# A change to a kernel

A Trainium2 kernel in raw Bass. Each change is traced through the code before it is run; then its result is given, and at the end why.

## The inputs

The reference program's inputs, by name, type and shape:

~~~text
L0_attn_x: float32 [4, 1024, 512]
L0_attn_wq: float32 [512, 512]
L0_attn_wk: float32 [512, 128]
L0_attn_wv: float32 [512, 128]
L0_attn_wo: float32 [512, 512]
L0_attn_gq: float32 [1, 4, 128]
L0_attn_gk: float32 [1, 128]
L0_ffn_gate_w: float32 [32, 512]
L0_ffn_bias: float32 [32]
L0_ffn_w_gate: float32 [32, 256, 512]
L0_ffn_w_up: float32 [32, 256, 512]
L0_ffn_w_down: float32 [32, 512, 256]
L0_ffn_sg: float32 [256, 512]
L0_ffn_su: float32 [256, 512]
L0_ffn_sd: float32 [512, 256]
~~~

## The kernel

This version passes the check below. Parts that the changes do not touch are left out, as marked.

~~~python
from contextlib import ExitStack
import numpy as np
import concourse.bass as bass
from concourse import mybir
F32 = mybir.dt.float32
F32R = mybir.dt.float32r
BF16 = mybir.dt.bfloat16
I32 = mybir.dt.int32
U32 = mybir.dt.uint32
ALU = mybir.AluOpType
ACT = mybir.ActivationFunctionType
AX = mybir.AxisListType
P = 128
B, SEQ, D = 4, 1024, 512
TOK = B * SEQ
NT = TOK // P
KB = D // P
E, TOPK, FF = 32, 6, 256
FB = FF // P
CAP = 192
# ... lines 21 to 25 left out
GTOK = GT * P
# ... lines 27 to 45 left out
def split_products(pe, out, hi_lo_weights, hi_lo_moving, first, last):
    wh, wl = hi_lo_weights
    mh, ml = hi_lo_moving
    pe.matmul(out, wh, mh, start=first, stop=False)
    pe.matmul(out, wh, ml, start=False, stop=False)
    return pe.matmul(out, wl, mh, start=False, stop=last)
class Kept:
    pass
def own_semaphore(nc, k, name):
    k.ffn_semaphores.append(nc.alloc_semaphore(name=name))
    return k.ffn_semaphores[-1]
def allocate_kept(nc, ctx):
    k = Kept()
    k.ffn_semaphores = []
    def sb(name, shape, dt):
        return ctx.enter_context(nc.sbuf_tensor(name, shape, dt))
# ... lines 62 to 76 left out
def setup(nc, a, k, htab, accs):
    with ExitStack() as ctx:
        sb = lambda name, shape, dt: ctx.enter_context(nc.sbuf_tensor(name, shape, dt))
        sem = lambda name: ctx.enter_context(nc.semaphore(name))
# ... lines 81 to 88 left out
        with nc.Block() as block:
# ... lines 90 to 109 left out
            def _(act):
# ... lines 111 to 113 left out
                act.activation(k.router[:, :, 0, :], raw_router[:, :, :], ACT.Copy).then_inc(hi_ready, 1)
# ... lines 115 to 118 left out
                act.activation(k.shared_hi[:, 0:WGU], raw_shared[:, 0:WGU], ACT.Copy).then_inc(hi_ready, 1)
                act.wait_ge(loaded["shared_down"], 16)
                act.activation(k.shared_hi[:, WGU:], raw_shared[:, WGU:], ACT.Copy).then_inc(hi_ready, 1)
# ... lines 122 to 128 left out
def dense_ffn(nc, a, k, n, src, acc, htab, logits, ht_hi, ht_lo):
    with ExitStack() as ctx:
        sb = lambda name, shape, dt: ctx.enter_context(nc.sbuf_tensor(f"{name}{n}", shape, dt))
        pb = lambda name: ctx.enter_context(nc.psum_tensor(f"{name}{n}", [P, 512], F32))
        sem = lambda name: own_semaphore(nc, k, f"{name}{n}")
# ... lines 134 to 140 left out
        silu = [sb(f"d_silu{b}_", [P, GTOK], F32) for b in range(FB)]
        inter = [sb(f"d_inter{b}_", [P, GTOK], F32) for b in range(FB)]
# ... lines 143 to 145 left out
        ps_gate = [pb(f"d_ps_gate{b}_") for b in range(FB)]
        ps_up = [pb(f"d_ps_up{b}_") for b in range(FB)]
# ... lines 148 to 154 left out
        y_stored = [sem(f"d_y_stored{u}_") for u in range(2)]
# ... lines 156 to 158 left out
        gu_ready, silu_ready, mul_ready = sem("d_gu_ready"), sem("d_silu_ready"), sem("d_mul_ready")
# ... lines 160 to 172 left out
        with nc.Block() as block:
            @block.sync
            def _(sp):
                def load(g, u, m):
                    sp.dma_start(x[u][:, 2 * m:2 * m + 2, :], half(src, g, m)).then_inc(x_loaded[u][m], 16)
                for u in range(2):
                    sp.sem_inc(h_stored[u], 16)
                    sp.sem_inc(y_stored[u], 16)
# ... lines 181 to 192 left out
                def body(i, u, load_last=False):
# ... lines 194 to 203 left out
                    sp.dma_start(group(acc, g), y[u][:, :, :]).then_inc(y_stored[u], 16)
# ... lines 205 to 211 left out
                for u in range(2):
                    sp.wait_ge(h_stored[u], 16 * (G // 2 + 1))
                    sp.wait_ge(y_stored[u], 16 * ((GA + 1 - u) // 2 + 1))
# ... lines 215 to 225 left out
            def _(act):
# ... lines 227 to 229 left out
                def turn(g, u, late=False):
                    for c in range(KB):
                        act.wait_ge(t_ready, 4 * g + c + 1)
                        act.activation(ht_hi[u][:, c, :], t_bank(c, late)[:, :], ACT.Copy).then_inc(t_hi, 1)
                    act.wait_ge(lg_ready, g + 1)
                    act.activation(lg_t[:, :], lg_banks(late)[0][0:3 * E, :], ACT.Copy).then_inc(lg_out, 1)
                def inner(g, u, b):
                    act.wait_ge(gu_ready, 2 * g + b + 1)
                    act.activation(silu[b][:, :], ps_gate[b][:, :], ACT.Silu).then_inc(silu_ready, 1)
                    act.wait_ge(mul_ready, 2 * g + b + 1 + 2)
                    act.activation(in_hi[u][:, b, :], inter[b][:, :], ACT.Copy).then_inc(ihi_ready, 1)
# ... lines 241 to 257 left out
            def _(dve):
                dve.sem_inc(t_lo, 2)
                dve.sem_inc(mul_ready, 2)
                dve.sem_inc(y_done, 2)
# ... lines 262 to 286 left out
                def take_logits(g, late=False):
                    dve.wait_ge(lg_turned, g + 1)
                    dve.tensor_scalar(logits[:, bass.ds(g * GT, GT), :],
                                      lg_banks(late)[1][:, 0:GT * 3 * E].rearrange("p (j c) -> p j c", j=GT)[:, :, 0:2 * E],
                                      1.0, None, ALU.mult).then_inc(lg_taken, 1)
                def inner(g, u, b):
                    dve.wait_ge(silu_ready, 2 * g + b + 1)
                    dve.tensor_tensor(inter[b][:, :], silu[b][:, :], ps_up[b][:, :], ALU.mult)
                    dve.drain()
                    dve.tensor_scalar(inter[b][:, :], inter[b][:, :], SWIGLU_LIMIT, -SWIGLU_LIMIT,
                                      ALU.min, ALU.max).then_inc(mul_ready, 1)
# ... lines 298 to 300 left out
                def body(i, u):
# ... lines 302 to 307 left out
                    dve.wait_ge(y_stored[u], 16 * i + 16)
                    if n == 0:
                        dve.wait_ge(att_split, 2 + u)
                    def add_residual(j):
                        dve.wait_ge(d_ready, 4 * g + j + 1)
                        dve.scalar_tensor_tensor(y[u][:, j, :], d_bank[j][:, :], 0.5, x[u][:, j, :],
                                                 ALU.mult, ALU.add).then_inc(y_done, 1)
# ... lines 315 to 338 left out
            def _(pe):
# ... lines 340 to 346 left out
                def router(g, u, late=False):
                    pe.wait_ge(t_lo, 4 * g + 4 + 2)
                    for c in range(KB):
                        for part, ht in enumerate((ht_hi, ht_lo)):
                            got = pe.matmul(lg_banks(late)[0][0:3 * E, :], k.router[:, c, :, :].rearrange("p s e -> p (s e)"),
                                            ht[u][:, c, :], start=(c == 0 and part == 0),
                                            stop=(c == KB - 1 and part == 1))
# ... lines 354 to 360 left out
                def gate_up(g, u, b):
                    pe.wait_ge(mul_ready, 2 * g + b + 1)
                    for n_, (bank, at) in enumerate(((ps_gate[b], b * P), (ps_up[b], FF + b * P))):
                        if b == 0:
                            pe.wait_ge(y_done, 4 * g + n_ + 1)
                        for c in range(KB):
                            got = split_products(pe, bank[:, :], (gu_hi[:, c, at:at + P], gu_lo[:, c, at:at + P]),
                                                 (ht_hi[u][:, c, :], ht_lo[u][:, c, :]), c == 0, c == KB - 1)
                    got.then_inc(gu_ready, 1)
                def down(g, u, j, b):
                    pe.wait_ge(ilo_ready, 2 * g + b + 1)
                    tok = slice(j * P, (j + 1) * P)
                    got = split_products(pe, d_bank[j][:, :], (in_hi[u][:, b, tok], in_lo[u][:, b, tok]),
                                         (dn_hi[:, b, :], dn_lo[:, b, :]), b == 0, b == FB - 1)
                    if b == FB - 1:
# ... lines 376 to 393 left out
                for c in range(KB):
# ... lines 395 to 401 left out
                pe.wait_ge(mul_ready, FB * GA + 2)
                pe.wait_ge(y_done, 4 * GA + 2)
                pe.wait_ge(lg_taken, GA + 1)
                for g in range(GA + 1, G):
                    pe.wait_ge(h_ready, g + 1)
                    for c in range(KB):
# ... lines 408 to 413 left out
def route(nc, a, k, n, src, acc, htab, logits, ht_hi, ht_lo, slots, raw, w_loaded, y_stored):
    with ExitStack() as ctx:
        sb = lambda name, shape, dt: ctx.enter_context(nc.sbuf_tensor(f"{name}{n}", shape, dt))
        pb = lambda name: ctx.enter_context(nc.psum_tensor(f"{name}{n}", [P, 512], F32))
        sem = lambda name: own_semaphore(nc, k, f"{name}{n}")
# ... lines 419 to 447 left out
        ps_cum = [pb(f"r_ps_cum{i}_") for i in range(2)]
        ps_tot = [pb(f"r_ps_tot{i}_") for i in range(2)]
        ps_tab = pb("r_ps_tab")
        xs = [sb(f"r_xs{u}_", [P, GT, D], F32) for u in range(2)]
        silu, inter = sb("r_silu", [P, GTOK], F32), sb("r_inter", [P, GTOK], F32)
        raw_a = silu[:, 0:SA * E].rearrange("p (s e) -> p s e", e=E)
        raw_b = inter[:, :].rearrange("p (s e) -> p s e", e=E)
        in_hi, in_lo = sb("r_in_hi", [P, FB, GTOK], F32R), sb("r_in_lo", [P, FB, GTOK], F32R)
        ps_gate, ps_up = pb("r_ps_gate"), pb("r_ps_up")
        gu_banks = lambda g, b: {(GA, 1): ps_cum, (GA + 2, 1): ps_tot}.get((g, b), (ps_gate, ps_up))
        d_bank = lambda g, j: (ps_gate, ps_up, ps_tot[0], ps_tot[1])[j] if g == GA + 2 else ps_down[j % 2]
        ps_down = [pb("r_ps_down"), ps_tab]
        gu_hi = k.shared_hi[:, 0:WGU].rearrange("p (k c) -> p k c", k=KB)
        gu_lo = k.shared_lo[:, 0:WGU].rearrange("p (k c) -> p k c", k=KB)
        dn_hi = k.shared_hi[:, WGU:].rearrange("p (k c) -> p k c", k=FB)
        dn_lo = k.shared_lo[:, WGU:].rearrange("p (k c) -> p k c", k=FB)
        group = lambda ap, g: ap[g * GTOK:(g + 1) * GTOK, :].rearrange("(j p) d -> p j d", p=P)
        x_loaded = [sem(f"r_x_loaded{u}_") for u in range(2)]
        gu_ready, silu_ready, mul_ready = sem("r_gu_ready"), sem("r_silu_ready"), sem("r_mul_ready")
# ... lines 467 to 480 left out
        with nc.Block() as block:
            @block.sync
            def _(sp):
# ... lines 484 to 490 left out
                def store(g):
                    sp.wait_ge(y_done, 4 * (g - GA) + 4)
                    sp.dma_start(group(acc, g), xs[(g - GA) % 2][:, :, :]).then_inc(y_stored[(g - GA) % 2], 16)
                for u, g in ((HT_OF[GA], GA), (HT_OF[GA + 1], GA + 1)):
                    sp.wait_ge(gu_ready, FB * (g - GA) + FB)
                    sp.dma_start(raw[u][:, :], a["w_experts"][u, :, :]).then_inc(w_loaded[u], 16)
                    if g == GA:
                        store(GA)
                        sp.wait_ge(y_stored[0], 16)
# ... lines 500 to 507 left out
            def _(act):
# ... lines 509 to 514 left out
                def inner(g, b):
                    at = FB * (g - GA) + b
                    act.wait_ge(gu_ready, at + 1)
                    act.activation(silu[:, :], gu_banks(g, b)[0][:, :], ACT.Silu).then_inc(silu_ready, 1)
                    act.wait_ge(mul_ready, at + 1)
                    act.activation(in_hi[:, b, :], inter[:, :], ACT.Copy).then_inc(ihi_ready, 1)
                act.wait_ge(loaded, 16 * 10)
                act.activation(iota_a[:, :, :], raw_a, ACT.Copy)
                act.activation(iota_b[:, :, :], raw_b, ACT.Copy).then_inc(iotas, 1)
# ... lines 524 to 532 left out
                with act.Fori(0, NT // HOTS) as i:
                    for u in range(HOTS):
                        act.wait_ge(hots, HOTS * i + u + 1)
                        act.wait_ge(tabbed, HOTS * i + u + 1)
                        act.activation(tile_a[u][:, :, :, :], hot_a[u][:, :, :, :], ACT.Copy,
                                       scale=tile_id[:, bass.ds(HOTS * i + u, 1)]).then_inc(ida, 1)
            @block.gpsimd
            def _(pool):
                pool.memset(no_slots[:, :], 0.0).then_inc(zeroed, 1)
                def split_inner(g, b):
                    pool.wait_ge(ihi_ready, FB * (g - GA) + b + 1)
                    pool.tensor_tensor(in_lo[:, b, :], inter[:, :], in_hi[:, b, :].bitcast(F32),
# ... lines 545 to 548 left out
                pool.tensor_tensor(t1[:, :, :], score[:, :, :], mask[:, :, :], ALU.mult).then_inc(weighed, 1)
# ... lines 550 to 552 left out
                pool.tensor_tensor(t1[:, :, :], t1[:, :, :], per_token(per_tok[:, :]), ALU.mult).then_inc(w_done, 1)
# ... lines 554 to 556 left out
                with pool.Fori(0, NT // HOTS) as i:
                    for u in range(HOTS):
                        pool.wait_ge(hots, HOTS * i + u + 1)
                        pool.wait_ge(tabbed, HOTS * i + u + 1)
                        pool.sem_inc(seen, 1)
                        pool.tensor_scalar(part_a[u][:, :, :, :], hot_a[u][:, :, :, :], part_id[:, :], 1.0,
                                           ALU.mult, ALU.mult).then_inc(idt, 1)
            @block.vector
            def _(dve):
                def inner(g, b):
                    at = FB * (g - GA) + b
                    dve.wait_ge(silu_ready, at + 1)
                    if at:
                        dve.wait_ge(ilo_ready, at)
                    dve.tensor_tensor(inter[:, :], silu[:, :], gu_banks(g, b)[1][:, :], ALU.mult)
                    dve.drain()
                    dve.tensor_scalar(inter[:, :], inter[:, :], SWIGLU_LIMIT, -SWIGLU_LIMIT,
                                      ALU.min, ALU.max).then_inc(mul_ready, 1)
                def add_residual(g, j):
# ... lines 576 to 578 left out
                    dve.scalar_tensor_tensor(xs[u][:, j, :], d_bank(g, j)[:, :], 0.5, xs[u][:, j, :],
                                             ALU.mult, ALU.add).then_inc(y_done, 1)
                dve.tensor_tensor(t1[:, :, :], logits[:, :, 0:E], logits[:, :, E:2 * E], ALU.add).then_inc(lg_sum, 1)
                dve.wait_ge(exp_done, 1)
                dve.tensor_scalar(t5[:, :, :], t3[:, :, :], 1.0 / 3.0, -0.5, ALU.mult, ALU.add)
# ... lines 584 to 586 left out
                dve.tensor_tensor(t2[:, :, :], t5[:, :, :], t3[:, :, :], ALU.mult)
                dve.drain()
                dve.scalar_tensor_tensor(t5[:, :, :], t2[:, :, :], 1.0, t3[:, :, :], ALU.add, ALU.mult)
# ... lines 590 to 593 left out
                dve.scalar_tensor_tensor(t5[:, :, :], t1[:, :, :], 0.0, t4[:, :, :], ALU.max, ALU.add).then_inc(sp_done, 1)
# ... lines 595 to 597 left out
                dve.tensor_tensor(t1[:, :, :], score[:, :, :],
                                  bias[:, :].rearrange("p (o e) -> p o e", o=1).to_broadcast(wide), ALU.add)
# ... lines 600 to 609 left out
                dve.tensor_reduce(per_tok[:, :], t2[:, :, :], AX.X, ALU.add)
                dve.tensor_tensor_scan(flat(t4), flat(seg), flat(t3), 0.0, ALU.mult, ALU.add)
# ... lines 612 to 614 left out
                dve.tensor_tensor(t5[:, :, :], t4[:, :, :], per_token(per_tok[:, :]), ALU.add)
                add_residual(GA, 2)
                dve.drain()
                dve.scalar_tensor_tensor(t4[:, :, :], t5[:, :, :], float(TOPK), t3[:, :, :], ALU.is_le, ALU.mult)
                add_residual(GA, 3)
                dve.drain()
                dve.tensor_tensor(mask[:, :, :], t4[:, :, :], t2[:, :, :], ALU.add).then_inc(mask_done, 1)
# ... lines 622 to 631 left out
                dve.tensor_tensor_scan(flat(t3), flat(seg), flat(t2), 0.0, ALU.mult, ALU.add)
# ... lines 633 to 637 left out
                for i in range(2):
                    dve.tensor_tensor(t5[:, i * NT // 2:(i + 1) * NT // 2, :],
                                      ps_cum[i][:, :].rearrange("p (t e) -> p t e", e=E),
                                      by_expert(t4)[:, :, i * NT // 2:(i + 1) * NT // 2].rearrange("p e t -> p t e"),
                                      ALU.add)
                dve.drain()
                dve.scalar_tensor_tensor(t2[:, :, :], t5[:, :, :], float(CAP), mask[:, :, :], ALU.is_le, ALU.mult)
                dve.wait_ge(weighed, 1)
                dve.tensor_reduce(per_tok[:, :], t1[:, :, :], AX.X, ALU.add)
                dve.drain()
                dve.reciprocal(top8[:, :, 0:1].rearrange("p t o -> p (t o)"), per_tok[:, :])
                dve.scalar_tensor_tensor(t3[:, :, :], t5[:, :, :], -1.0 - NO_SLOT, t2[:, :, :], ALU.add, ALU.mult)
                dve.drain()
                dve.tensor_scalar(per_tok[:, :], top8[:, :, 0:1].rearrange("p t o -> p (t o)"), ROUTE_SCALE * 0.5, None,
                                  ALU.mult).then_inc(inverted, 1)
# ... lines 653 to 656 left out
                dve.tensor_scalar(code, flat(t3), NO_SLOT, None, ALU.add)
# ... lines 658 to 679 left out
                for g in range(E // EG):
                    dve.tensor_tensor(picked[:, g, :, :],
                                      ps_tab[0:SA * EG, g * EG * SB_:(g + 1) * EG * SB_].rearrange("p (s e) -> p s e", e=EG),
                                      diag[:, :, :], ALU.mult)
                dve.drain()
                for g in range(E // EG):
                    dve.tensor_reduce(table[:, g, :], picked[:, g, :, :], AX.X, ALU.add)
                dve.drain()
                dve.tensor_scalar(table2[:, :, :], table[:, :, :], float(DUMP), None, ALU.add).then_inc(tab_done, 1)
# ... lines 689 to 691 left out
                dve.tensor_tensor(by_group[:, :, :, :].rearrange("p g a e -> p g (a e)"),
# ... lines 693 to 695 left out
                                  ALU.mult).then_inc(grouped, 1)
# ... lines 697 to 701 left out
                dve.tensor_scalar(off[:, :], idx[:, :], float(DUMP), dump[:, :], ALU.is_ge, ALU.mult)
# ... lines 703 to 705 left out
                dve.tensor_tensor(slots[:, 0:2 * E].rearrange("s (e h) -> s h e", h=2), in_halves(idx), in_halves(off), ALU.add)
            @block.tensor
            def _(pe):
                pe.wait_ge(zeroed, 1)
                def gate_up(g, b):
                    at = FB * (g - GA) + b
                    if (g, b) == (GA + 2, 1):
                        pe.wait_ge(tot_read, 1)
                    elif at > 1:
                        pe.wait_ge(mul_ready, 1 if at == 2 else at)
                    for bank, col in zip(gu_banks(g, b), (b * P, FF + b * P)):
                        for c in range(KB):
                            got = split_products(pe, bank[:, :], (gu_hi[:, c, col:col + P], gu_lo[:, c, col:col + P]),
                                                 (ht_hi[HT_OF[g]][:, c, :], ht_lo[HT_OF[g]][:, c, :]), c == 0, c == KB - 1)
                    got.then_inc(gu_ready, 1)
                def down(g, j):
# ... lines 722 to 724 left out
                    pe.wait_ge(ilo_ready, FB * (g - GA) + FB)
                    tok = slice(j * P, (j + 1) * P)
                    for b in range(FB):
                        got = split_products(pe, d_bank(g, j)[:, :], (in_hi[:, b, tok], in_lo[:, b, tok]),
                                             (dn_hi[:, b, :], dn_lo[:, b, :]), b == 0, b == FB - 1)
# ... lines 730 to 736 left out
                pe.wait_ge(mul_ready, 2)
                pe.wait_ge(mask_done, 1)
                for i in range(2):
                    cols = flat(mask)[:, i * 512:(i + 1) * 512]
                    pe.matmul(ps_cum[i][:, :], k.upto_bf[:, :], cols, start=True, stop=True)
                    got = pe.matmul(ps_tot[i][:, :], k.ones_bf[:, :], cols, start=True, stop=True)
                got.then_inc(counted, 1)
                pe.sem_inc(tabbed, HOTS)
# ... lines 745 to 781 left out
def routed_experts(nc, a, k, n, htab, acc, slots, raw, w_loaded, y_stored):
    with ExitStack() as ctx:
        sb = lambda name, shape, dt: ctx.enter_context(nc.sbuf_tensor(f"{name}{n}", shape, dt))
        pb = lambda name: ctx.enter_context(nc.psum_tensor(f"{name}{n}", [P, 512], F32))
        sem = lambda name: own_semaphore(nc, k, f"{name}{n}")
        TC = 2 * CAP
        THIRD = WALL // 3
        w_hi = [sb(f"e_w_hi{u}_", [P, WALL], F32R) for u in range(2)]
        w_lo = [sb(f"e_w_lo{u}_", [P, WALL], F32R) for u in range(2)]
        gather_idx = [sb(f"e_gather_idx{u}_", [HALF, 2], U32) for u in range(2)]
        add_idx = [sb(f"e_add_idx{u}_", [HALF, 2], U32) for u in range(2)]
# ... lines 793 to 816 stand in the diff
            def _(sp):
                with sp.Fori(0, E // 2 - 1) as i:
                    for u in range(2):
                        e = 2 * i + u
                        sp.wait_ge(lo_ready, 3 * e + 3)
                        sp.dma_start(raw[u][:, :], a["w_experts"][bass.ds(e + 2, 1), :, :].rearrange("o p c -> p (o c)")).then_inc(w_loaded[u], 16)
            @block.gpsimd
            def _(pool):
                pool.sem_inc(y_free, 2)
                def gather(u):
                    for q in range(2):
                        pool.indirect_dma_start(xg[u][q][:, :], None, htab,
                                                bass.IndirectOffsetOnAxis(ap=gather_idx[u][:, q:q + 1], axis=0)).then_inc(gathered[u], 16)
                def scatter(i, u, first=False):
                    e = 2 * i + u
                    pool.wait_ge(y_ready, 2 * e + 2 + 2)
                    if not first:
                        pool.wait_ge(added, 32 * e)
                        pool.sem_inc(y_free, 1)
                    pool.sem_inc(seen, 1)
                    for q in range(2):
                        pool.indirect_dma_start(acc, bass.IndirectOffsetOnAxis(ap=add_idx[u][:, q:q + 1], axis=0),
                                                y[u][q][:, :], None, compute_op=ALU.add).then_inc(added, 16)
                def gather_next(i, u):
                    pool.wait_ge(col_done, 2 * i + u + 1)
                    pool.sem_inc(seen, 1)
# ... lines 843 to 850 left out
                pool.wait_ge(y_stored[0], 16 * 2)
                pool.wait_ge(y_stored[1], 16)
# ... lines 853 to 863 left out
                pool.wait_ge(added, 32 * E)
            @block.scalar
            def _(act):
                act.sem_inc(y_ready, 2)
                def split(i, u, c):
                    cols = slice(c * THIRD, (c + 1) * THIRD)
                    act.wait_ge(w_loaded[u], 16 * i + 16)
                    act.activation(w_hi[u][:, cols], raw[u][:, cols], ACT.Copy).then_inc(hi_ready, 1)
                def turn(i, u):
                    e = 2 * i + u
# ... lines 874 to 882 stand in the diff
                def weigh(i, u):
                    e = 2 * i + u
                    act.wait_ge(y_free, e + 1)
                    act.wait_ge(col_done, e + 1)
                    act.activation(add_idx[u][:, :], slots[:, bass.ds(2 * e, 2)], ACT.Copy)
                    for q in range(2):
                        act.wait_ge(d_ready, 2 * e + q + 1)
                        act.activation(y[u][q][:, :], ps_down[q][0:HALF, :], ACT.Copy,
                                       scale=wcol[:, bass.ds(2 * e + q, 1)]).then_inc(y_ready, 1)
                def step(i, u, ahead=True, behind=True):
                    ni, nu = (i, 1) if u == 0 else (i + 1, 0)
                    pi = i if u == 1 else i - 1
# ... lines 895 to 903 stand in the diff
                    if ahead:
                        split(ni, nu, 2)
                split(0, 0, 0)
# ... lines 907 to 912 stand in the diff
                    step(i + 1, 0)
                step(E // 2 - 1, 1, ahead=False)
                weigh(E // 2 - 1, 1)
            @block.vector
# ... lines 917 to 922 stand in the diff
                    dve.wait_ge(hi_ready, 3 * e + c + 1)
                    dve.tensor_tensor(w_lo[u][:, cols], raw[u][:, cols], w_hi[u][:, cols].bitcast(F32),
                                      ALU.subtract).then_inc(lo_ready, 1)
                def turn(i, u):
                    e = 2 * i + u
                    for c in range(2):
                        dve.wait_ge(t_hi, 2 * e + c + 1)
                        dve.tensor_tensor(part(xt[u], c, 1), turned(c), part(xt[u], c, 0).bitcast(F32),
                                          ALU.subtract).then_inc(t_lo, 1)
                    for q in range(2):
# ... lines 933 to 943 stand in the diff
                                      ALU.subtract).then_inc(ilo_ready, 1)
                def step(i, u, ahead=True):
                    ni, nu = (i, 1) if u == 0 else (i + 1, 0)
# ... lines 947 to 953 stand in the diff
                        split(ni, nu, 2)
                split(0, 0, 0)
                split(0, 0, 1)
                turn(0, 0)
                split(0, 0, 2)
                step(0, 0)
                with dve.Fori(0, E // 2 - 1) as i:
                    step(i, 1)
                    step(i + 1, 0)
                step(E // 2 - 1, 1, ahead=False)
            @block.tensor
            def _(pe):
                def turn(i, u):
                    e = 2 * i + u
                    pe.wait_ge(gathered[u], 32 * i + 32)
                    for c in range(2):
                        pe.wait_ge(t_lo, 2 * e + c + 1)
                        for b in range(2):
                            for q in range(2):
                                at = b * CAP + q * HALF
                                got = pe.transpose(ps_t[c][:, at:at + HALF],
                                                   xg[u][q][:, (2 * c + b) * P:(2 * c + b + 1) * P],
                                                   k.ident[0:HALF, 0:HALF])
                        got.then_inc(t_ready, 1)
                def into(i, u, bank, at, ready):
# ... lines 979 to 996 stand in the diff
                    pe.wait_ge(lo_ready, 3 * e + 3)
                    pe.wait_ge(ilo_ready, e + 1)
                    for q in range(2):
                        pe.wait_ge(y_ready, 2 * e + q + 1)
                        for b in range(FB):
                            s = slice(b * CAP + q * HALF, b * CAP + (q + 1) * HALF)
                            got = split_products(pe, ps_down[q][0:HALF, :], (in_hi[u][:, s], in_lo[u][:, s]),
                                                 (w[0][:, b, :], w[1][:, b, :]), b == 0, b == FB - 1)
                        got.then_inc(d_ready, 1)
                turn(0, 0)
# ... lines 1007 to 1016 left out
def attention(nc, a, k, src, dst):
# ... lines 1018 to 1020 left out
    with ExitStack() as ctx:
        sb = lambda name, shape, dt: ctx.enter_context(nc.sbuf_tensor(name, shape, dt))
        sem = lambda name: ctx.enter_context(nc.semaphore(name))
# ... lines 1024 to 1036 left out
        ht = [[sb(f"q_ht{part}{u}", [P, KB, P], F32R) for u in range(2)] for part in range(2)]
# ... lines 1038 to 1050 left out
        wide = [ctx.enter_context(nc.psum_tensor(f"a_wide{i}", [P, SEQ], F32)) for i in range(2)]
        bank = [ctx.enter_context(nc.psum_tensor(f"a_bank{i}", [P, 512], F32)) for i in range(4)]
        ps_t = [wide[0][:, 0:512], wide[0][:, 512:1024]]
        ps_q = [wide[1][:, 0:512], bank[0][:, :]]
        ps_kv = [wide[1][:, 512:1024], bank[1][:, :]]
        ps_qt, ps_kt = bank[2][:, :], bank[3][:, :]
        ps_s, ps_p, ps_o, ps_y = wide, [bank[0][:, :], bank[1][:, :]], bank[2][:, :], bank[3][:, :]
# ... lines 1058 to 1070 left out
        y_stored = [sem(f"a_y_stored{u}") for u in range(2)]
# ... lines 1072 to 1084 left out
        with nc.Block() as block:
            @block.sync
            def _(sp):
                for t, name in ((cos, "cos"), (sin, "sin"), (gains, "gains")):
                    sp.dma_start(t[:, :, :], a[name]).then_inc(loaded, 16)
                for u in range(2):
                    sp.sem_inc(y_stored[u], 16)
# ... lines 1092 to 1096 left out
                def load_res(b, s):
                    row = sp.snap(b * SEQ + s * P)
                    sp.wait_ge(y_stored[s % 2], b * 16 * (NQ // 2) + 16 * (s // 2) + 16)
                    sp.dma_start(res[s % 2][:, :], src[bass.ds(row, P), :]).then_inc(r_loaded[s % 2], 16)
                def store(b, s):
                    row = sp.snap(b * SEQ + s * P)
                    sp.wait_ge(y_done, tiles0(b) + s + 1 + 1)
                    sp.dma_start(dst[bass.ds(row, P), :], res[s % 2][:, :]).then_inc(y_stored[s % 2], 16)
# ... lines 1105 to 1109 left out
                def body(b, ahead):
# ... lines 1111 to 1114 left out
                    for s in range(NQ):
# ... lines 1116 to 1118 left out
                        if ahead and s == 4:
                            load_x(b + 1, 0)
                            load_x(b + 1, 1)
                        if ahead and s == NQ - 2:
# ... lines 1123 to 1125 left out
                for u in range(2):
                    sp.wait_ge(y_stored[u], 16 * (B * NQ // 2 + 1))
            @block.scalar
            def _(act):
                act.sem_inc(exp_ready, 2)
# ... lines 1131 to 1133 left out
                def turn(b, j):
                    act.wait_ge(t_ready, tiles0(b) + j + 1)
                    act.activation(ht[0][j % 2][:, :, :].rearrange("p k t -> p (k t)"), ps_t[j % 2],
                                   ACT.Copy).then_inc(t_hi, 1)
                def unload(b, j):
                    act.wait_ge(proj_ready, tiles0(b) + j + 1)
                    act.activation(v[0][:, j, :], ps_kv[j % 2][:, DH:2 * DH], ACT.Copy)
                    act.wait_ge(gained_ready, tiles0(b) + j + 1)
                    act.activation(raw[:, 0:H, :].rearrange("p m d -> p (m d)"), ps_q[j % 2], ACT.Copy)
                    act.activation(raw[:, H, :], ps_kv[j % 2][:, 0:DH], ACT.Copy).then_inc(raw_ready, 1)
# ... lines 1144 to 1150 left out
                def turn_qk(b, j):
                    act.wait_ge(qk_turned, tiles0(b) + j + 1)
                    tok = slice(j * P, (j + 1) * P)
                    act.activation(qt[0][:, :, tok], ps_qt.rearrange("p (m t) -> p m t", m=H), ACT.Copy)
                    act.activation(kt_[0][:, tok], ps_kt[:, 0:P], ACT.Copy).then_inc(qk_hi, 1)
# ... lines 1156 to 1161 left out
                def turn_prob(b, s, c):
                    at = base[s] + c
                    act.wait_ge(p_turned, blocks0(b) + at + 1)
                    act.activation(pt[0][at % 2][:, :], ps_p[at % 2], ACT.Copy).then_inc(p_hi, 1)
                def collect(b, s):
                    act.wait_ge(o_ready, tiles0(b) + s + 1)
                    act.activation(ot[0][:, :], ps_o, ACT.Copy).then_inc(o_hi, 1)
# ... lines 1169 to 1174 left out
                def body(b, ahead):
# ... lines 1176 to 1191 left out
                    for s in range(NQ):
                        if s:
                            collect(b, s - 1)
                        for m in range(H):
# ... lines 1196 to 1199 left out
                            if ahead and s == NQ - 1 and m in (0, 1):
                                root(b + 1, m)
                    if ahead:
# ... lines 1203 to 1205 left out
                    if ahead:
# ... lines 1207 to 1209 left out
            def _(dve):
                dve.sem_inc(t_lo, 2)
                dve.sem_inc(rot_ready, 2)
                dve.sem_inc(qk_lo, 1)
                dve.sem_inc(p_lo, 2)
                dve.sem_inc(o_lo, 1)
                dve.sem_inc(y_done, 1)
# ... lines 1217 to 1224 left out
                def normalise(j):
                    dve.tensor_scalar(h[j % 2][:, :], x[j % 2][:, :], mv[j % 2][:, 0:1], rstd[j % 2][:, :],
                                      ALU.subtract, ALU.mult).then_inc(h_ready, 1)
# ... lines 1228 to 1239 left out
                def window(b, w):
# ... lines 1241 to 1254 left out
                    for m in range(2):
                        dve.tensor_tensor(by_half(by_cos, m), by_half(gained, m),
                                          cos[:, j:j + 1, :].to_broadcast([P, HK, half]), ALU.mult)
# ... lines 1258 to 1264 left out
                    dve.tensor_scalar(q_scale[:, j, :], inv_rms[:, 0:H], softmax_scale, None, ALU.mult)
# ... lines 1266 to 1269 left out
                    dve.tensor_tensor(by_cos[:, H, :], by_cos[:, H, :], by_sin[:, H, :], ALU.add)
                    dve.tensor_tensor(rot[j % 2][:, 0:H, :], by_cos[:, 0:H, :], by_sin[:, 0:H, :], ALU.add)
                    dve.drain()
                    dve.tensor_scalar(rot[j % 2][:, H, :], by_cos[:, H, :], inv_rms[:, H:HK], None,
                                      ALU.mult).then_inc(rot_ready, 1)
                def maximum(b, i):
# ... lines 1276 to 1279 left out
                    dve.tensor_scalar(neg_max[:, u:u + 1], top[:, u:u + 1], q_scale[:, i // H, i % H:i % H + 1],
                                      -1.0, ALU.mult, ALU.mult).then_inc(m_ready, 1)
# ... lines 1282 to 1293 left out
                def add_residual(b, s):
# ... lines 1295 to 1297 left out
                    dve.tensor_tensor(res[u][:, :], ps_y, res[u][:, :], ALU.add).then_inc(y_done, 1)
# ... lines 1299 to 1326 left out
                def body(b, ahead):
# ... lines 1328 to 1338 left out
                    for s in range(NQ):
                        if s:
                            collect(b, s - 1)
                        for m in range(H):
# ... lines 1343 to 1351 left out
                            if ahead and s == NQ - 1 and m in (0, 1):
                                (first_stats, first_roots)[m](b + 1)
                    if ahead:
                        first_turns(b + 1)
                    collect(b, NQ - 1)
                    if ahead:
# ... lines 1358 to 1361 left out
            def _(pool):
                pool.sem_inc(gained_ready, 1)
                def rotate(b, j):
                    pool.wait_ge(rot_ready, tiles0(b) + j + 2)
                    pool.wait_ge(raw_ready, tiles0(b) + j + 1)
                    pool.sem_inc(seen, 1)
                    pool.tensor_tensor(gained[:, :, :], raw[:, :, :], gains[:, :, :], ALU.mult).then_inc(gained_ready, 1)
                    pool.drain()
                    for m in range(2):
                        one, other = slice(m * half, (m + 1) * half), slice((1 - m) * half, (2 - m) * half)
                        got = pool.tensor_tensor(by_sin[:, :, one], gained[:, :, other],
                                                 sin[:, j:j + 1, one].to_broadcast([P, HK, half]), ALU.mult)
# ... lines 1374 to 1376 left out
                def body(b, ahead):
                    for w in range(1, NQ + 1):
                        rotate(b, w - 1)
                    for i in range(HEADS):
                        u = i % (2 * H)
                        pool.wait_ge(inv_ready, heads0(b) + i + 1)
                        pool.sem_inc(seen, 1)
                        pool.tensor_scalar(prob[:, i % RING, 0:width(i)], prob[:, i % RING, 0:width(i)], inv[:, u:u + 1],
                                           1.0, ALU.mult, ALU.mult).then_inc(p_ready, 1)
                over_batches(pool, prepare, body)
            @block.tensor
            def _(pe):
                def turn(b, j):
                    pe.wait_ge(h_ready, tiles0(b) + j + 1)
                    for c in range(KB):
                        got = pe.transpose(ps_t[j % 2][:, c * P:(c + 1) * P], h[j % 2][:, c * P:(c + 1) * P], k.ident[:, :])
                    got.then_inc(t_ready, 1)
                def project(b, j):
# ... lines 1395 to 1397 left out
                    for bank_, at, n in ((ps_kv[u], H * DH, 2 * DH), (ps_q[u], 0, H * DH)):
                        for c in range(KB):
                            got = split_products(pe, bank_[:, 0:n], (ht[0][u][:, c, :], ht[1][u][:, c, :]),
                                                 (k.wqkv_hi[:, c, at:at + n], k.wqkv_lo[:, c, at:at + n]),
                                                 c == 0, c == KB - 1)
# ... lines 1403 to 1412 left out
                def scores(b, i):
# ... lines 1414 to 1419 left out
                    for at in range(0, width(i), 512):
                        cols = slice(at, min(at + 512, width(i)))
                        out = ps_s[i % 2][:, cols]
                        pe.matmul(out, qh, kt_[0][:, cols], start=True, stop=False)
                        if cols.stop == width(i):
                            pe.matmul(ps_s[i % 2][:, tok], k.ident_bf[:, :], k.causal_bf[:, :], start=False, stop=False)
                        pe.matmul(out, qh, kt_[1][:, cols], start=False, stop=False)
                        got = pe.matmul(out, ql, kt_[0][:, cols], start=False, stop=True)
# ... lines 1428 to 1502 left out
def staged_buffers(nc, places, n):
    part = KB * GTOK * 4
    ht_hi, ht_lo, raw = [], [], []
    for u in range(2):
        at = (nc.sbuf_base + 31) // 32 * 32
        places.enter_context(nc.sbuf_tensor(f"place{u}_{n}", [P, 2 * KB * GTOK], F32))
# ... lines 1509 to 1512 left out
def build_program(nc, a, out):
    with ExitStack() as ctx:
# ... lines 1515 to 1519 left out
        def ffn(n, src, acc):
            with nc.sbuf_tensor(f"slots{n}", [HALF, 2 * E + 4], U32) as slots, ExitStack() as places:
                ht_hi, ht_lo, raw = staged_buffers(nc, places, n)
                w_loaded = [own_semaphore(nc, k, f"e_w_loaded{u}_{n}") for u in range(2)]
                y_stored = [own_semaphore(nc, k, f"r_y_stored{u}_{n}") for u in range(2)]
# ... lines 1525 to 1595 left out
    got = run_bass_kernel_spmd(nc, [arrays], core_ids=[0])
    return got.results[0]["out"][0:TOK].reshape(B, SEQ, D)
~~~

## The check

Each version is built for the chip and then run in the instruction-level simulator with its race detector on. The run must end, and the outputs must be finite and agree with the reference within bounds. A version can fail by a data race, a semaphore race, a deadlock, NaN or inf, wrong values, a read of memory that it has not written, or a refusal by the build. The simulator fills memory that was never written with NaN and refuses most reads of bytes that still belong to an earlier tile. The race detector takes semaphore waits and drains, with what follows from them, as order. Queue order serves between TensorE's matmuls and transposes, except in the row-tile case below; on another engine it does not order a compute instruction's write after an earlier compute instruction's read, whatever the distance. It also counts as data races, when nothing orders them, two engines on one PSUM bank and 32-partition quadrant, reads included; two matmuls from different row tiles of one tiling mode into one bank and quadrant; and two Pool instructions in which different Q7 cores both read or both write the same 16 partitions, the cores being counted from each operand's start partition. A wait on an engine's compute instruction covers its earlier compute instructions. Most reads of SBUF or PSUM bytes last written under another tensor's name are refused, padding included.

## Change 1, to the kernel above

~~~diff
--- before.py
+++ after.py
@@ -793,24 +793,30 @@
         xg = [[sb(f"e_xg{u}{q}_", [HALF, ROW], F32) for q in range(2)] for u in range(2)]
         xt = [sb(f"e_xt{u}_", [P, KB, 2, CAP], F32R) for u in range(2)]
         wcol = sb("e_wcol", [HALF, 2 * E], F32)
+        gate_low, up_low = sb("e_gate_low", [P, FB, CAP], F32), sb("e_up_low", [P, FB, CAP], F32)
+        gate_sum, up_sum = sb("e_gate_sum", [P, FB, CAP], F32), sb("e_up_sum", [P, FB, CAP], F32)
         silu = [sb(f"e_silu{u}_", [P, TC], F32) for u in range(2)]
         inter = [sb(f"e_inter{u}_", [P, TC], F32) for u in range(2)]
         in_hi = [sb(f"e_in_hi{u}_", [P, TC], F32R) for u in range(2)]
         in_lo = [sb(f"e_in_lo{u}_", [P, TC], F32R) for u in range(2)]
         y = [[sb(f"e_y{u}{q}_", [HALF, D], F32) for q in range(2)] for u in range(2)]
         ps_t = [pb(f"e_ps_t{i}_") for i in range(2)]
-        ps_gate = [pb(f"e_ps_gate{u}_") for u in range(2)]
-        ps_up = [pb(f"e_ps_up{u}_") for u in range(2)]
+        ps_gate = ctx.enter_context(nc.psum_tensor(f"e_ps_gate{n}", [P, FB * 512], F32))
+        ps_up = ctx.enter_context(nc.psum_tensor(f"e_ps_up{n}", [P, FB * 512], F32))
         ps_down = [pb(f"e_ps_down{q}_") for q in range(2)]
         gathered = [sem(f"e_gathered{u}_") for u in range(2)]
         added, y_free, seen = sem("e_added"), sem("e_y_free"), sem("e_seen_by_gpsimd")
         hi_ready, lo_ready = sem("e_hi_ready"), sem("e_lo_ready")
         t_ready, t_hi, t_lo, col_done = sem("e_t_ready"), sem("e_t_hi"), sem("e_t_lo"), sem("e_col_done")
         gate_ready, up_ready = sem("e_gate_ready"), sem("e_up_ready")
+        gate_low_ready, up_low_ready = sem("e_gate_low_ready"), sem("e_up_low_ready")
+        gate_sum_ready, up_sum_ready = sem("e_gate_sum_ready"), sem("e_up_sum_ready")
         silu_ready, mul_ready = sem("e_silu_ready"), sem("e_mul_ready")
         ihi_ready, ilo_ready = sem("e_ihi_ready"), sem("e_ilo_ready")
         d_ready, y_ready = sem("e_d_ready"), sem("e_y_ready")
         part = lambda t, c, m: t[:, 2 * c:2 * c + 2, m, :]
+        high, low = (lambda bank, m=m: bank[:, :].rearrange("p (b o) -> p b o", b=FB)[:, :, m * CAP:(m + 1) * CAP]
+                     for m in range(2))
         turned = lambda c: ps_t[c][:, 0:TC].rearrange("p (k s) -> p k s", k=2)
         with nc.Block() as block:
             @block.sync
@@ -874,9 +880,16 @@
                     for c in range(2):
                         act.wait_ge(t_ready, 2 * e + c + 1)
                         act.activation(part(xt[u], c, 0), turned(c), ACT.Copy).then_inc(t_hi, 1)
+                def unload_gate(i, u):
+                    act.wait_ge(gate_ready, 2 * i + u + 1)
+                    act.activation(gate_low[:, :, :], low(ps_gate), ACT.Copy).then_inc(gate_low_ready, 1)
+                def unload_up(i, u):
+                    act.wait_ge(up_ready, 2 * i + u + 1)
+                    act.activation(up_low[:, :, :], low(ps_up), ACT.Copy).then_inc(up_low_ready, 1)
                 def gate(i, u):
-                    act.wait_ge(gate_ready, 2 * i + u + 1)
-                    act.activation(silu[u][:, :], ps_gate[u][:, 0:TC], ACT.Silu).then_inc(silu_ready, 1)
+                    act.wait_ge(gate_sum_ready, 2 * i + u + 1 + 1)
+                    act.activation(silu[u][:, :], gate_sum[:, :, :].rearrange("p b s -> p (b s)"),
+                                   ACT.Silu).then_inc(silu_ready, 1)
                 def split_inner(i, u):
                     act.wait_ge(mul_ready, 2 * i + u + 1 + 2)
                     act.activation(in_hi[u][:, :], inter[u][:, :], ACT.Copy).then_inc(ihi_ready, 1)
@@ -895,9 +908,11 @@
                     if ahead:
                         turn(ni, nu)
                         split(ni, nu, 0)
-                    gate(i, u)
+                    unload_gate(i, u)
                     if ahead:
                         split(ni, nu, 1)
+                    gate(i, u)
+                    unload_up(i, u)
                     split_inner(i, u)
                     if behind:
                         weigh(pi, nu)
@@ -907,6 +922,8 @@
                 split(0, 0, 1)
                 turn(0, 0)
                 split(0, 0, 2)
+                act.wait_ge(y_stored[0], 16 * 2)
+                act.wait_ge(y_stored[1], 16)
                 step(0, 0, behind=False)
                 with act.Fori(0, E // 2 - 1) as i:
                     step(i, 1)
@@ -917,6 +934,8 @@
             def _(dve):
                 dve.sem_inc(t_lo, 2)
                 dve.sem_inc(mul_ready, 2)
+                dve.sem_inc(gate_sum_ready, 1)
+                dve.sem_inc(up_sum_ready, 1)
                 def split(i, u, c):
                     e = 2 * i + u
                     cols = slice(c * THIRD, (c + 1) * THIRD)
@@ -933,11 +952,17 @@
                         dve.tensor_scalar(wcol[:, bass.ds(2 * e + q, 1)], xg[u][q][:, bass.ds(D + e, 1)],
                                                 1.0, None, ALU.mult)
                     dve.tensor_copy(gather_idx[u][:, :], slots[:, bass.ds(2 * e + 4, 2)]).then_inc(col_done, 1)
+                def add_gate(i, u):
+                    dve.wait_ge(gate_low_ready, 2 * i + u + 1)
+                    dve.tensor_tensor(gate_sum[:, :, :], high(ps_gate), gate_low[:, :, :], ALU.add).then_inc(gate_sum_ready, 1)
+                def add_up(i, u):
+                    dve.wait_ge(up_low_ready, 2 * i + u + 1)
+                    dve.tensor_tensor(up_sum[:, :, :], high(ps_up), up_low[:, :, :], ALU.add).then_inc(up_sum_ready, 1)
+                    dve.drain()
                 def gate(i, u):
-                    e = 2 * i + u
-                    dve.wait_ge(silu_ready, e + 1)
-                    dve.wait_ge(up_ready, e + 1)
-                    dve.tensor_tensor(inter[u][:, :], silu[u][:, :], ps_up[u][:, 0:TC], ALU.mult).then_inc(mul_ready, 1)
+                    dve.wait_ge(silu_ready, 2 * i + u + 1)
+                    dve.tensor_tensor(inter[u][:, :], silu[u][:, :], up_sum[:, :, :].rearrange("p b s -> p (b s)"),
+                                      ALU.mult).then_inc(mul_ready, 1)
                 def split_inner(i, u):
                     dve.wait_ge(ihi_ready, 2 * i + u + 1)
                     dve.tensor_tensor(in_lo[u][:, :], inter[u][:, :], in_hi[u][:, :].bitcast(F32),
@@ -947,7 +972,10 @@
                     if ahead:
                         turn(ni, nu)
                         split(ni, nu, 0)
+                    add_gate(i, u)
+                    if ahead:
                         split(ni, nu, 1)
+                    add_up(i, u)
                     gate(i, u)
                     split_inner(i, u)
                     if ahead:
@@ -979,18 +1007,20 @@
                     w = [t[u][:, 0:WGU].rearrange("p (k c) -> p k c", k=KB) for t in (w_hi, w_lo)]
                     for b in range(FB):
                         cols = slice(at + b * P, at + (b + 1) * P)
-                        out = bank[:, b * CAP:(b + 1) * CAP]
+                        out = bank[:, b * 512:b * 512 + TC]
                         for c in range(KB):
-                            got = split_products(pe, out, (w[0][:, c, cols], w[1][:, c, cols]),
-                                                 (xt[u][:, c, 0, :], xt[u][:, c, 1, :]), c == 0, c == KB - 1)
+                            pe.matmul(out, w[0][:, c, cols], xt[u][:, c, :, :], start=c == 0, stop=False)
+                            got = pe.matmul(out[:, 0:CAP], w[1][:, c, cols], xt[u][:, c, 0, :], start=False,
+                                            stop=c == KB - 1)
                     got.then_inc(ready, 1)
                 def gate_up(i, u):
                     e = 2 * i + u
                     pe.wait_ge(t_lo, 2 * e + 2 + 2)
                     pe.wait_ge(lo_ready, 3 * e + 2)
-                    pe.wait_ge(mul_ready, e + 1)
-                    into(i, u, ps_gate[u], 0, gate_ready)
-                    into(i, u, ps_up[u], FF, up_ready)
+                    pe.wait_ge(gate_sum_ready, e + 1)
+                    into(i, u, ps_gate, 0, gate_ready)
+                    pe.wait_ge(up_sum_ready, e + 1)
+                    into(i, u, ps_up, FF, up_ready)
                 def down(i, u):
                     e = 2 * i + u
                     w = [t[u][:, WGU:].rearrange("p (k c) -> p k c", k=FB) for t in (w_hi, w_lo)]
~~~

### Trace

1. The hunks, in order.
   - Allocation: adds SBUF `gate_low`, `up_low`, `gate_sum`, `up_sum`, each `[P, FB, CAP]` F32 (384 floats, 1536 bytes). `ps_gate` and `ps_up` go from two one-bank tensors each to one `[P, 1024]` tensor each. Four semaphores and the views `high` and `low` are added.
   - ScalarE: adds `unload_gate` and `unload_up`. `gate` reads `gate_sum`. The step is reordered, and two `y_stored` waits stand before `step(0, 0)`.
   - VectorE: adds two initial increments, `add_gate`, `add_up` and a drain. `gate` reads `up_sum`, and its `up_ready` wait goes.
   - TensorE: `into` issues a 384-column matmul and a 192-column matmul per `c`. `gate_up` waits on the sum semaphores instead of `mul_ready`.

2. PSUM layout. Each new tensor is 4096 bytes, two banks. The total is `ps_t` 2, gate 2, up 2, down 2, which is 8, as before. `out = bank[:, b * 512:b * 512 + TC]` gives columns 0:384 and 512:896, so each matmul stays in one bank. `high` views columns 0:192 of each bank and `low` views 192:384. The default `m=m` binds 0 and 1 correctly.

3. Does the arithmetic still hold? `xt[u][:, c, :, :]` holds the high part at index 0 and the low part at index 1. The first matmul gives wh·xh in columns 0:192 and wh·xl in 192:384. The second adds wl·xh to 0:192. The sum high + low is the three products of `split_products`. At c=0 the start flag covers all 384 columns, so both halves are overwritten. The 192-column matmul then finds set bits and accumulates. At c=1 to 3 everything accumulates. The two values of `b` use different banks, so neither start clears the other.

4. The low half never gets `stop=True`. The Trainium skill's PSUM page says the last flag has no observable effect, so the data is complete. Whether the builder objects to a 3-D moving operand `[P, 2, 192]` against a 2-D output of 384 is not shown. The element counts agree and the operand is contiguous, so no printed line gives a refusal.

5. First trip, e=0. VectorE raises `gate_sum_ready` to 1 and `up_sum_ready` to 1. TensorE waits for 1 on each and proceeds. ScalarE `unload_gate` waits `gate_ready` 1 and raises `gate_low_ready` to 1. VectorE adds, and `gate_sum_ready` becomes 2. ScalarE `gate` waits 0+0+1+1 = 2 and then runs Silu. `unload_up` waits `up_ready` 1, `add_up` makes `up_sum_ready` 2, and `gate` multiplies. `split_inner` waits `mul_ready` 3, which is 2 plus one multiply.

6. Is there a cycle? ScalarE's step e order is turn(e+1), split 0, unload_gate, split 1, gate, unload_up, split_inner, weigh(e-1), split 2. VectorE mirrors it: turn, split 0, add_gate, split 1, add_up, gate, split_inner, split 2. VectorE `split(e+1, 1)` needs ScalarE's split 1, which follows only `unload_gate`. ScalarE `gate` needs `add_gate`, which precedes VectorE's split 1. TensorE `gate_up(e)` needs step e-1 results only: `add_gate(e-1)`, `add_up(e-1)`, split(e, 1) and turn(e). Its up half waits for `add_up(e-1)`, which needs the already issued up half of e-1. For e=17, TensorE waits for 18 on both, which is 1 plus 17 sums. For e=31, it waits for 32. The last step has `ahead=False`, and both engines omit the same turns and splits. TensorE's calling order is left out, but any order serving the old step satisfies these conditions if gate_up(e) does not need step e. No cycle appears.

7. PSUM sharing. Do ScalarE and VectorE read the gate banks together? VectorE waits `gate_low_ready` e+1, which ScalarE's read raises, so no. The next TensorE write waits `gate_sum_ready`, which follows both reads. The up banks work the same way through `up_low_ready` and `up_sum_ready`.

8. The single buffers, between e-1 and e.
   - `gate_low`: ScalarE rewrites it after its `gate(e-1)` waited for `add_gate(e-1)`. Ordered.
   - `up_low`: ScalarE rewrites it after `split_inner(e-1)` waited for the multiply e-1, and a wait covers the earlier `add_up`. Ordered.
   - `gate_sum`: VectorE rewrites it after `gate(e-1)` waited `silu_ready`, which ScalarE's read raised. Ordered.
   - `up_sum`: VectorE reads it in multiply e-1 and writes it in `add_up(e)`, on one queue. Queue order does not suffice. VectorE `split_inner(e-1)` waits `ihi_ready`, which ScalarE raises only after `mul_ready` of e-1. That chain orders it.

9. VectorE read after write: `up_sum` is written by `add_up` and read at once by `gate`. The skill's Vector page warns that the pipeline flush does not protect this. `dve.drain()` stands between them, and `silu_ready` protects `silu`.

10. What did the removed waits protect? TensorE's `mul_ready` wait guarded the old banks, now guarded as in step 7. Rewriting `w_hi[nu]` and `xt[nu]` in step e needs gate_up(e-1) finished. ScalarE waited `up_ready` e in `unload_up(e-1)`, so this holds. VectorE's `w_lo` and low `xt` writes follow `hi_ready` and `t_hi` from there. Third 2 of the weights follows `weigh(e-1)` and its `d_ready`. `inter[u]` rewritten at e, against VectorE's own read in split_inner(e-2), is ordered by the drain in `add_up(e)`. ScalarE's read of it was waited on through `ihi_ready`. `silu[u]` at e follows the multiply e-2 through `mul_ready`.

11. The allocation shift. The new tensors push `silu`, `inter`, `in_hi`, `in_lo` and `y` up by 6144 bytes, possibly onto the preceding block's `r_xs` buffers, whose stores may be in flight. The stores of GA and GA+2 bring `y_stored[0]` to 32, and GA+1 brings `y_stored[1]` to 16. ScalarE waits for exactly these before it writes `gate_low`. VectorE's first writes to `gate_sum`, `up_sum` and `inter` follow a ScalarE increment after that point. TensorE writes none of them. Tensors written earlier, `w_hi`, `xt`, `wcol` and `xg`, keep their places. The Pool queue already waits for the same values, so they are reached.

12. Semaphore order. `gate_sum_ready` and `up_sum_ready` are raised only by VectorE. Their first data increments depend on TensorE having passed the wait for 1, so counts cannot mix. Each low-ready semaphore has ScalarE as its one source. The clearing code and the total semaphore count are left out. Growth is four per call.

13. Operands. Each VectorE add has one PSUM input and one SBUF input. All operands start at partition 0. The rearrangement `p b s -> p (b s)` is contiguous and yields 384, as `silu` and `inter` have. ScalarE reads PSUM in fp32. All new buffers are written before being read. The whole SBUF total cannot be formed, and growth is 6 KiB.

14. Weighing. No fault survived. The riskiest new access is the reuse of the single `up_sum`, closed by the `ihi_ready` wait for the write and `dve.drain()` for the read. Next are the displaced buffers against route's stores, closed by the two `y_stored` waits. The residual risk is a builder view of the 3-D moving operand, or space. The forecast is a pass.

Verdict before the run: it passes the check (chance of passing: 80 in 100).

### Result

The version passed the check. It also gave the right result on a Trainium2 chip.

## Why change 1 passed

A near version failed with a data race:

~~~text
RaceCondition: Single-core race (core 0)
WRITE(e_in_hi0_0) without proper synchronization with prior op READ(r_xs0_0) that updates r_y_stored0_0 to 32, but this WRITE only waited on r_y_stored0_0 >= 16. The prior op is SDMA packets on HWDGE queue of SP (qSPDynamicHW) engines 0,1,2,3,4,5,6,7,8,9,10,11,12,13,14,15 (#59 on engine 0).
Prior Instruction I-1294 :  SP DMACopy wait:S[r_y_done0]>=12 out=[dt.float32@x_after_ffn_set+1835008:[[512, 128], [65536, 4], [1, 512]]] in=[dt.float32@r_xs0_0_set:[[2048, 128], [512, 4], [1, 512]]] queue=qSPDynamicHW mode=Copy oob_is_err=True cce_op=AluOpType.bypass single_packet=False ant_dge_precooked=True  update:S[r_y_stored0_0]+=16
[cut]
~~~

From that version to this one:

~~~diff
--- before.py
+++ after.py
@@ -923,4 +923,6 @@
                 turn(0, 0)
                 split(0, 0, 2)
+                act.wait_ge(y_stored[0], 16 * 2)
+                act.wait_ge(y_stored[1], 16)
                 step(0, 0, behind=False)
                 with act.Fori(0, E // 2 - 1) as i:
~~~

The place most likely to break is the start of the expert phase. The four new buffers, two low copies and two sums (4 × 1536 = 6144 bytes), stand before `silu`, `inter`, `in_hi`, `in_lo` and `y`, so those move up. The near version's message shows `e_in_hi0_0` lying on `r_xs0_0`, the source of route's last `store`: it waits `S[r_y_done0]>=12`, which is group GA + 2, and it is the transfer that brings `r_y_stored0_0` to 32. The write had inherited only `>= 16`.

The added lines are `act.wait_ge(y_stored[0], 16 * 2)` and `act.wait_ge(y_stored[1], 16)`. They stand on ScalarE before `step(0, 0, behind=False)`, hence before `split_inner` writes `in_hi`. VectorE's first writes to the sums, `inter` and `in_lo` inherit them through `gate_low_ready`, `up_low_ready` and `ihi_ready`. The Pool queue's own waits do not order ScalarE.

The rule: a compute instruction's write over a DMA's source needs that DMA known complete, here by its full completion count. The message shows it for the checker. The Trainium skill's DMA page says only the full increment means that all the data has landed. What kept `in_hi` safe before the change is likely its lower address; no address is printed.

Within the loop, `dve.drain()`, the sum semaphores and the waits on `silu_ready`, `mul_ready` and `ihi_ready` keep the single buffers right.

The trace in hindsight. The forecast was right. Step 11 decided it: it found the 6144-byte shift and the values 32 and 16, which the near version's message bears out for `y_stored[0]`. Steps 4 and 13 left open whether the build takes `xt[u][:, c, :, :]` as moving operand and whether space suffices; the result settles both. Steps 6 and 12 rested on left-out lines, the TensorE calling order and the clearing and total of semaphores; the pass settles both, and the chip gave the right result. Step 11 hedged with "possibly onto" for the overlap; the message names one such pair, `e_in_hi0_0` on `r_xs0_0`.

To carry over. When new buffers are allocated ahead of others in a phase that reuses an earlier phase's space, check that each engine's first write to a shifted buffer comes after the full completion count of the earlier phase's stores, directly or through another engine's semaphore.
